# Sync-queue schedule of the position-bias skew writes and reads around the expert phase

A Trainium2 kernel in raw Bass, reviewed for correctness before it was run.

## The reference

~~~python
import numpy as np
import jax
import jax.numpy as jnp
def _softmax(x, axis=-1):
    return jax.nn.softmax(x, axis=axis)
def _gelu(x):
    return jax.nn.gelu(x, approximate=True)
def _silu(x):
    return jax.nn.silu(x)
def _sigmoid(x):
    return jax.nn.sigmoid(x)
def _layernorm(x, axis=-1, eps=1e-05):
    m = jnp.mean(x, axis=axis, keepdims=True)
    v = jnp.var(x, axis=axis, keepdims=True)
    return (x - m) / jnp.sqrt(v + eps)
def _scatter_add(tgt, idx, src, axis=0):
    return tgt.at[idx].add(src)
def _segment_sum(src, seg, n):
    return jax.ops.segment_sum(src, seg, n)
kernel_name = 'mk_prb_d1_jaxref_r8_ee417d'
def setup_inputs(seed: int=0):
    np.random.seed(seed)
    _w = jnp.asarray
    def _L0_attn_setup():
        import jax, jax.numpy as jnp
        import numpy as np
        import math
        B, T, E, H, DQ, NB, MAXLEN = (4, 128, 128, 16, 64, 10, 128)
        NEG = -1000000000.0
        def _attn_forward(X, Wq, bq, Wk, Wv, Wproj, bproj, Wr, br, b_nd):
            b, t, e = X.shape
            maxlen = b_nd.shape[1]
            nb = b_nd.shape[0]
            h = H
            dq = Wq.shape[1] // h
            Q = (X @ Wq + bq).reshape(b, t, h, dq).transpose(0, 2, 1, 3)
            K = (X @ Wk).reshape(b, t, h, dq).transpose(0, 2, 1, 3)
            V = (X @ Wv).reshape(b, t, h, dq).transpose(0, 2, 1, 3)
            R = (X @ Wr + br).reshape(b, t, h, nb).transpose(0, 2, 1, 3)
            d = jnp.arange(t)[:, None] - jnp.arange(t)[None, :]
            valid = (d >= 0) & (d < maxlen)
            bias = jnp.where(valid, 0.0, NEG).astype(jnp.float32)
            D_ntT = jnp.where(valid[None, :, :], b_nd[:, jnp.clip(d, 0, maxlen - 1)], 0.0)
            extra = jnp.einsum('bhtn,ntp->bhtp', R, D_ntT)
            logits = jnp.einsum('bhtd,bhpd->bhtp', Q, K) / math.sqrt(dq) + bias + extra
            W = jax.nn.softmax(logits, axis=-1)
            A = jnp.einsum('bhtp,bhpd->bhtd', W, V)
            A = A.transpose(0, 2, 1, 3).reshape(b, t, h * dq)
            return A @ Wproj + bproj
        key = jax.random.key(seed)
        k = jax.random.split(key, 10)
        X = jax.random.normal(k[0], (B, T, E), jnp.float32)
        Wq = jax.random.normal(k[1], (E, H * DQ), jnp.float32) * (0.1 / math.sqrt(E))
        bq = jnp.zeros((H * DQ,), jnp.float32)
        Wk = jax.random.normal(k[2], (E, H * DQ), jnp.float32) * (0.2 / math.sqrt(E))
        Wv = jax.random.normal(k[3], (E, H * DQ), jnp.float32) * (1.0 / math.sqrt(E))
        Wproj = jax.random.normal(k[4], (H * DQ, E), jnp.float32) * (1.0 / math.sqrt(H * DQ))
        bproj = jnp.zeros((E,), jnp.float32)
        Wr = jax.random.normal(k[5], (E, H * NB), jnp.float32) * (0.1 / math.sqrt(E))
        br = jnp.zeros((H * NB,), jnp.float32)
        b_nd = jax.random.normal(k[6], (NB, MAXLEN), jnp.float32) * 0.2
        return dict(X=X, Wq=Wq, bq=bq, Wk=Wk, Wv=Wv, Wproj=Wproj, bproj=bproj, Wr=Wr, br=br, b_nd=b_nd)
    _L0_attn_in = _L0_attn_setup()
    def _L0_ffn_setup():
        import jax, jax.numpy as jnp
        import numpy as np
        TOP_K = 2
        key = jax.random.key(seed)
        ks = jax.random.split(key, 6)
        B, T, H, E, F = (2, 256, 128, 8, 512)
        s = 0.02
        return {'hidden_states': jax.random.normal(ks[0], (B, T, H), dtype=jnp.float32), 'router_w': jax.random.normal(ks[1], (E, H), dtype=jnp.float32) * s, 'w1': jax.random.normal(ks[2], (E, F, H), dtype=jnp.float32) * s, 'b1': jax.random.normal(ks[3], (E, F), dtype=jnp.float32) * s, 'w2': jax.random.normal(ks[4], (E, H, F), dtype=jnp.float32) * s, 'b2': jax.random.normal(ks[5], (E, H), dtype=jnp.float32) * s}
    _L0_ffn_in = _L0_ffn_setup()
    _d = {'L0_attn_X': _L0_attn_in['X'], 'L0_attn_Wq': _L0_attn_in['Wq'], 'L0_attn_bq': _L0_attn_in['bq'], 'L0_attn_Wk': _L0_attn_in['Wk'], 'L0_attn_Wv': _L0_attn_in['Wv'], 'L0_attn_Wproj': _L0_attn_in['Wproj'], 'L0_attn_bproj': _L0_attn_in['bproj'], 'L0_attn_Wr': _L0_attn_in['Wr'], 'L0_attn_br': _L0_attn_in['br'], 'L0_attn_b_nd': _L0_attn_in['b_nd'], 'L0_ffn_router_w': _L0_ffn_in['router_w'], 'L0_ffn_w1': _L0_ffn_in['w1'], 'L0_ffn_b1': _L0_ffn_in['b1'], 'L0_ffn_w2': _L0_ffn_in['w2'], 'L0_ffn_b2': _L0_ffn_in['b2']}
    _x0 = _d['L0_attn_X']
    _d['L0_attn_X'] = jax.random.normal(jax.random.fold_in(jax.random.key(seed), 1), (32, 256, 128), dtype=_x0.dtype)
    del _x0
    return _d
def reference(L0_attn_X, L0_attn_Wq, L0_attn_bq, L0_attn_Wk, L0_attn_Wv, L0_attn_Wproj, L0_attn_bproj, L0_attn_Wr, L0_attn_br, L0_attn_b_nd, L0_ffn_router_w, L0_ffn_w1, L0_ffn_b1, L0_ffn_w2, L0_ffn_b2):
    def _L0_attn_ref(X, Wq, bq, Wk, Wv, Wproj, bproj, Wr, br, b_nd):
        import jax, jax.numpy as jnp
        import numpy as np
        import math
        B, T, E, H, DQ, NB, MAXLEN = (4, 128, 128, 16, 64, 10, 128)
        NEG = -1000000000.0
        def _attn_forward(X, Wq, bq, Wk, Wv, Wproj, bproj, Wr, br, b_nd):
            b, t, e = X.shape
            maxlen = b_nd.shape[1]
            nb = b_nd.shape[0]
            h = H
            dq = Wq.shape[1] // h
            Q = (X @ Wq + bq).reshape(b, t, h, dq).transpose(0, 2, 1, 3)
            K = (X @ Wk).reshape(b, t, h, dq).transpose(0, 2, 1, 3)
            V = (X @ Wv).reshape(b, t, h, dq).transpose(0, 2, 1, 3)
            R = (X @ Wr + br).reshape(b, t, h, nb).transpose(0, 2, 1, 3)
            d = jnp.arange(t)[:, None] - jnp.arange(t)[None, :]
            valid = (d >= 0) & (d < maxlen)
            bias = jnp.where(valid, 0.0, NEG).astype(jnp.float32)
            D_ntT = jnp.where(valid[None, :, :], b_nd[:, jnp.clip(d, 0, maxlen - 1)], 0.0)
            extra = jnp.einsum('bhtn,ntp->bhtp', R, D_ntT)
            logits = jnp.einsum('bhtd,bhpd->bhtp', Q, K) / math.sqrt(dq) + bias + extra
            W = jax.nn.softmax(logits, axis=-1)
            A = jnp.einsum('bhtp,bhpd->bhtd', W, V)
            A = A.transpose(0, 2, 1, 3).reshape(b, t, h * dq)
            return A @ Wproj + bproj
        return _attn_forward(X, Wq, bq, Wk, Wv, Wproj, bproj, Wr, br, b_nd)
    def _L0_ffn_ref(hidden_states, router_w, w1, b1, w2, b2):
        import jax, jax.numpy as jnp
        import numpy as np
        TOP_K = 2
        x = hidden_states
        router_logits = jnp.einsum('bth,eh->bte', x, router_w)
        topk_values, topk_indices = jax.lax.top_k(router_logits, TOP_K)
        topk_weights = jax.nn.softmax(topk_values.astype(jnp.float32), axis=-1).astype(x.dtype)
        h1 = jnp.einsum('bth,efh->btef', x, w1) + b1
        h1 = jax.nn.gelu(h1, approximate=False)
        expert_outputs = jnp.einsum('btef,ehf->bteh', h1, w2) + b2
        gather_idx = topk_indices[..., None]
        topk_expert_outputs = jnp.take_along_axis(expert_outputs, gather_idx, axis=2)
        mixed_output = jnp.sum(topk_expert_outputs * topk_weights[..., None], axis=2)
        return mixed_output
    x = L0_attn_X
    xn = _layernorm(x, axis=-1)
    x = x + _L0_attn_ref(xn, L0_attn_Wq, L0_attn_bq, L0_attn_Wk, L0_attn_Wv, L0_attn_Wproj, L0_attn_bproj, L0_attn_Wr, L0_attn_br, L0_attn_b_nd) + _L0_ffn_ref(xn, L0_ffn_router_w, L0_ffn_w1, L0_ffn_b1, L0_ffn_w2, L0_ffn_b2)
    return x
_drawn_inputs = setup_inputs
def setup_inputs(seed=0):
    import zlib
    import numpy as np
    out = dict(_drawn_inputs(seed))
    spreads = {'L0_attn_bq': (0.0, 0.8), 'L0_attn_bproj': (0.0, 0.1), 'L0_attn_br': (0.0, 0.8)}
    factors = {'L0_attn_Wq': 8.0,
     'L0_attn_Wk': 8.0,
     'L0_attn_Wr': 6.967,
     'L0_attn_b_nd': 4.653,
     'L0_ffn_b1': 8.0,
     'L0_ffn_b2': 3.954}
    for name, (base, spread) in spreads.items():
        noise = np.random.default_rng([zlib.crc32(name.encode()), seed]).standard_normal(out[name].shape)
        drawn = base * np.exp(spread * noise) if base else spread * noise
        out[name] = jnp.asarray(drawn.astype(out[name].dtype))
    for name, factor in factors.items():
        out[name] = (out[name] * factor).astype(out[name].dtype)
    return out
~~~

## The kernel before

This version passed the check below.

Parts that the change does not touch are left out, as marked.

~~~python
from contextlib import ExitStack
import concourse.bass as bass
from concourse import mybir
ALU = mybir.AluOpType
ACT = mybir.ActivationFunctionType
AX_X = mybir.AxisListType.X
F32 = mybir.dt.float32
F32R = mybir.dt.float32r
U32 = mybir.dt.uint32
I32 = mybir.dt.int32
P = 128
BANK = 512
NEG = -1.0e9
BIG = 3.0e38
EPS = 1e-5
def at(start, size):
    return slice(start, start + size) if isinstance(start, int) else bass.ds(start, size)
def here(i, h, heads, start):
    return heads if h >= 0 else i > start
def wait_from(engine, semaphore, value):
    if value > 0:
        engine.wait_ge(semaphore, value)
def build(nc, X, Wq, bq, Wk, Wv, Wproj, bproj, Wr, br, b_nd, router_w, w1, b1, w2, b2, out):
    B, T, E = X.shape
    NB, WIN = b_nd.shape
    H = Wr.shape[1] // NB
    DQ = Wq.shape[1] // H
    NX, FF, _ = w1.shape
    TILES = B * T // P
    PAIRS = H // 2
    QUADS = H // 4
    FC = FF // P
    BLOCKS = B * T // BANK
    PER = BANK // P
    TOP = 2
    ROWS = BANK // 2
    RT = ROWS // P
    STEPS = B * T // ROWS
    PLACES = (TOP * B * T - NX) // ROWS + NX
    SURE = TOP * B * T // ROWS
    HALF = B // 2 + 2
    GROUPS = H // PER
    RS = 3 * PER * NB
    RP = 2 * PER * NB
    SCALE = 1.0 / float(DQ) ** 0.5
    PB = 8
    LB = 4
    ROWS_AHEAD = 4
    WEIGHTS = 3
    XR = 2
    assert E == P and WIN == P and T == 2 * P and 2 * DQ == P and FC == 4 and NX == 8 and H == 16 and B == 32
    ctx = ExitStack()
    with ctx:
# ... lines 54 to 61 left out
        def sem(name):
            return ctx.enter_context(nc.semaphore(name))
# ... lines 64 to 218 left out
        ps = ctx.enter_context(nc.psum_tensor("ps", [P, 8, BANK], F32))
        ROW = 2 * P
        skew = nc.dram_tensor("skew", [2 * H * P * ROW], F32)
        x_place = nc.dram_tensor("x_place", [PLACES * ROWS + ROWS, E], F32)
        y_place = nc.dram_tensor("y_place", [PLACES * ROWS, E], F32)
        w1_d = nc.dram_tensor("w1_d", [NX, P, RAW1], F32)
        w2_d = nc.dram_tensor("w2_d", [NX, P, ROW2], F32)
# ... lines 226 to 332 left out
        H_BANK, Y_BANK, XB_BANK = (0, 1, 2, 3), (4, 5), (7, 6)
        S_BANK, PT_BANK, KEY_BANK, HEAD_BANK, MISC_BANK = ((0, 1), (2, 3)), 4, 5, 6, 7
        Q_MEAN_BANK, K_MEAN_BANK, V_MEAN_BANK, WR_MEAN_BANK = (0, 1), (2, 3), (0, 1), 7
        UNITS = [(0, 0, "v", 0, 0, 0), (0, 1, "g", 2, 1, 0), (0, 2, "r", 0, 0, 1), (0, 3, "g", 3, 0, 0),
# ... lines 337 to 339 left out
        START = [(kind, k, t, 0) for _, _, kind, k, t, ahead in UNITS if ahead]
        POSITIONS_OWN = [(g, t) for _, _, kind, g, t, ahead in UNITS if kind == "g" and not ahead]
        POSITIONS_DVE = [(g, t) for _, place, kind, g, t, _ in UNITS if kind == "g" and place == 1]
        POSITIONS_AHEAD = [(g, t) for _, _, kind, g, t, ahead in UNITS if kind == "g" and ahead]
        LAG = 2
        COUNT_AT = 2
        TURN_AT = {4 * i + d: 2 * i + (d == 2) for i in range(NX // 2) for d in (1, 2)}
        ALL, UNIT_AT, TURN_UNIT = list(START), {}, []
        for i in range(B):
            for d, place_at, kind, k, t, ahead in UNITS:
                if ahead and i + 1 == B:
                    continue
                UNIT_AT.setdefault((4 * i + d, place_at), []).append(len(ALL))
                ALL.append((kind, k, t, i + ahead))
                if (d, place_at) == (1, 1) and i == COUNT_AT:
                    UNIT_AT[4 * i + d, 2] = [len(ALL)]
                    ALL.append(("c", 0, 0, i))
                if (d, place_at) in ((1, 1), (2, 1)) and 4 * i + d in TURN_AT:
                    UNIT_AT[4 * i + d, 4 - d] = [len(ALL)]
                    TURN_UNIT.append(len(ALL))
                    ALL.append(("w", TURN_AT[4 * i + d], 0, i))
        DS = 4 * B
        MOVES = (2, 3, 3, 2)
        def moves_from(q):
            at_q = [q + n for n in range(DS - q) for _ in range(MOVES[(q + n) % QUADS])]
            return at_q[:TILES * TOP]
        spread_at, fetch_at = moves_from(4 * 4 + 1), moves_from(4 * HALF + 1)
        assert spread_at[-1] < 4 * HALF - 3 and fetch_at[-1] < DS - 3
        rows_at = [spread_at[4 * j] for j in range(TILES // 2)]
        block_at = [fetch_at[8 * n + 7] for n in range(BLOCKS)]
        def add_at(n, later):
            own = QUADS * (2 * n + 2) + 1 if n + 1 < BLOCKS else 0
            return max(block_at[n] + 1 + later, own)
        def moves_at(table, q):
            return [m for m, at_q in enumerate(table) if at_q == q]
        def unit_taken(engine, n):
            kind, k, t, seq = ALL[n]
            if kind == "v":
                engine.wait_ge(val_made, 4 * seq + (2 * k + t + 1))
            elif kind == "r":
                engine.wait_ge(r_copied, seq + 1)
            elif kind == "g":
                engine.wait_ge(g_made[2 * k + t], seq + 1)
            elif kind == "w":
                engine.wait_ge(w_made, k + 1)
            else:
                engine.wait_ge(counts_taken, 1)
        block = ctx.enter_context(nc.Block())
        @block.sync
        def _(sp):
            x_v = X.rearrange("b (u p) e -> p (b u) e", p=P)
            def load_x(q):
                sp.dma_start(acc[:, 16 * q:16 * q + 16, :], x_v[:, 16 * q:16 * q + 16, :]).then_inc(x_in[q], 16)
            sp.dma_start(rw_r[:, :], router_w).then_inc(small_in, 16)
            sp.dma_start(b_r[:, :], b_nd).then_inc(small_in, 16)
            sp.dma_start(b1_r[:, :], b1.rearrange("e (c f) -> (e c) f", c=FC)).then_inc(small_in, 16)
            load_x(0)
            sp.dma_start(br_row[:, :], br.partition_broadcast(1)).then_inc(wr_in, 16)
            sp.dma_start(wr_r[:, :], Wr).then_inc(wr_in, 16)
            load_x(1)
            sp.dma_start(bq_row[:, :], bq.partition_broadcast(1)).then_inc(wq_in, 16)
            sp.dma_start(wqk_r[:, 0, :], Wq).then_inc(wq_in, 16)
            load_x(2)
            load_x(3)
            sp.dma_start(wqk_r[:, 1, :], Wk).then_inc(wk_in, 16)
            sp.dma_start(wv_r[:, :], Wv).then_inc(wv_in, 16)
            sp.wait_ge(fill_made, 1)
            sp.dma_start(skew_rows(0, 0, H, P, P, ROW),
                         fill[:, :].unsqueeze(1).broadcast_to([P, H, P])).then_inc(filled, 16)
            def write_unit(i, g, t):
                sp.wait_ge(g_made[2 * g + t], i + 1)
                wait_from(sp, skew_in[2 * g + t], i * 16)
                src = gst[:, 2 * (g % 2) + t, :].rearrange("p (h j) -> p h j", h=PER)
                sp.dma_start(skew_rows(t, PER * g, PER, 0, P, ROW), src).then_inc(skew_out[t], 16)
                if t == 1:
                    sp.dma_start(skew_rows(t, PER * g, PER, P, P, ROW), src).then_inc(skew_out[t], 16)
            def read_unit(i, g, t):
                sp.wait_ge(skew_out[t], (i * GROUPS + g + 1) * 16 * (t + 1))
                wait_from(sp, logit_made, i * PAIRS + 2 * (g + 1) - PAIRS)
                dst, src = extra[:, PER * g:PER * g + PER, t * P:(t + 1) * P], skew_rows(t, PER * g, PER, P - 1, P, ROW - 1)
                sp.dma_start(dst, src).then_inc(skew_in[2 * g + t], 16)
            def positions(i, units):
                for n, (g, t) in enumerate(units):
                    write_unit(i, g, t)
                    if n > 0:
                        read_unit(i, *units[n - 1])
                read_unit(i, *units[-1])
            def spread_weights(seq):
                par = seq % 2
                sp.wait_ge(r_low, seq + 1)
                for u in range(2 * GROUPS):
                    wait_from(sp, g_made[u], seq - 1)
                for s, part in enumerate((r_hi, r_hi, r_lo)):
                    for a in range(2):
                        sp.dma_start(rT[par][s * PER * NB:(s + 1) * PER * NB, :, a, :].bitcast(F32),
                                     part[a * PER * NB:(a + 1) * PER * NB, :].bitcast(F32).rearrange("p (k q) -> p k q", q=T)
                                     ).then_inc(r_in[par], 16)
            out_v = out.rearrange("b (u p) e -> p (b u) e", p=P)
            def store(n):
                sp.wait_ge(added, 2 * TOP * (n + 1))
                sp.wait_ge(attn_added, QUADS * (2 * n + 2))
                sp.dma_start(out_v[:, PER * n:PER * n + PER, :], acc[:, PER * n:PER * n + PER, :]).then_inc(out_done, 16)
            zeros = zero[:, :].unsqueeze(1).broadcast_to([P, RT, E])
            zero_v = x_place[:, :].rearrange("(n p r) e -> n p r e", p=P, r=RT)
            def zero_block(n):
                sp.dma_start(zero_v[n, :, :, :], zeros).then_inc(zeroed, 16)
            def zero_pads(experts_of):
                sp.wait_ge(owner_made, 1)
                for e in experts_of:
                    row = sp.value_load(pad_row[0:1, e:e + 1], min_val=0, max_val=PLACES * ROWS)
                    sp.dma_start(x_place[bass.ds(row, ROWS), :].rearrange("(p r) e -> p r e", r=RT), zeros).then_inc(zeroed, 16)
            def fetch_rows(n):
                wait_from(sp, spread[n % XR], n // XR * 128)
                sp.dma_start(xrow[:, n % XR, :, :], x_v[:, PER * n:PER * n + PER, :]).then_inc(xrow_in[n % XR], 16)
            def load_turn(e):
                if e >= 2:
                    sp.wait_ge(misc_psum, TURN_UNIT[e - 2] + 1)
                sp.dma_start(w_raw[:, e % 2, :].rearrange("f (c h) -> f c h", c=FC),
                             w1[e, :, :].rearrange("(c f) h -> f c h", c=FC)).then_inc(w_in[e % 2], 16)
            def store_turn(e):
                sp.wait_ge(w_made, e + 1)
                sp.dma_start(w1_d[e, :, 0:FF], w_turned[:, e % 2, :]).then_inc(w_out[e % 2], 16)
            def others(q):
                if q - 1 in TURN_AT:
                    store_turn(TURN_AT[q - 1])
                    if TURN_AT[q - 1] + 2 < NX:
                        load_turn(TURN_AT[q - 1] + 2)
                for n in range(SURE, PLACES):
                    if (n - SURE) // 2 == q:
                        zero_block(n)
                if 13 <= q < 17:
                    zero_pads(range(2 * (q - 13), 2 * (q - 12)))
                for n in range(BLOCKS):
                    if rows_at[2 * n] - 2 == q:
                        fetch_rows(n)
                    if block_at[n] + 4 == q:
                        store(n)
            def sequence(i, more=True):
                others(4 * i)
                write_unit(i, *POSITIONS_OWN[0])
                write_unit(i, *POSITIONS_OWN[1])
                if more:
                    spread_weights(i + 1)
                read_unit(i, *POSITIONS_OWN[0])
                read_unit(i, *POSITIONS_OWN[1])
                others(4 * i + 1)
                if i == HALF - 1:
                    first_rows(1)
                positions(i, POSITIONS_OWN[2:])
                others(4 * i + 2)
                if i == HALF - 1:
                    first_rows(2)
                if more:
                    positions(i + 1, POSITIONS_AHEAD[:2])
                    others(4 * i + 3)
                    if i == HALF - 1:
                        first_rows(3)
                    positions(i + 1, POSITIONS_AHEAD[2:])
                else:
                    others(4 * i + 3)
            spread_weights(0)
            sp.dma_start(w2_raw[:, :, :], w2.rearrange("e h f -> h e f")).then_inc(w2_in, 16)
            sp.dma_start(wproj[:, :, :], Wproj.rearrange("(k d) e -> d k e", d=P)).then_inc(proj_in, 16)
            sp.dma_start(bproj_bc[:, :], bproj.partition_broadcast(P)).then_inc(bproj_in, 16)
            sp.wait_ge(filled, 16)
            write_unit(0, *POSITIONS_AHEAD[0])
            sp.wait_ge(w2_psum, NX)
            read_unit(0, *POSITIONS_AHEAD[0])
            positions(0, POSITIONS_AHEAD[1:])
            sp.wait_ge(w2_made, NX)
            sp.dma_start(w2_d[:, :, 0:FF].rearrange("e p c -> p e c"), w2t[:, :, :]).then_inc(w2_put, 16)
            load_turn(0)
            load_turn(1)
            sp.wait_ge(small_made, 3)
            sp.dma_start(w1_d[:, :, FF:RAW1].rearrange("e p c -> p e c"),
                         b1T[:, :].rearrange("p (e c) -> p e c", c=FC)).then_inc(biases_put, 16)
            sp.dma_start(w2_d[:, :, FF:ROW2].rearrange("e p c -> p e c"), b2.partition_broadcast(P)).then_inc(biases_put, 16)
            sp.wait_ge(zero_made, 1)
            expert = {}
            def first_weights(b):
                g = b % WEIGHTS
                wait_from(sp, w1_low, b - WEIGHTS + 1)
                e = expert[b] = sp.value_load(owner[0:1, b:b + 1], min_val=0, max_val=NX - 1)
                sp.dma_start(w1raw[:, g, :], w1_d[bass.ds(e, 1), :, :].rearrange("a p c -> p (a c)")
                             ).then_inc(w1raw_in[g], 16)
            def second_weights(b):
                g = b % WEIGHTS
                wait_from(sp, y_made, b - WEIGHTS + 1)
                sp.dma_start(w2b[:, g, :], w2_d[bass.ds(expert[b], 1), :, :].rearrange("a p c -> p (a c)")
                             ).then_inc(w2b_in[g], 16)
            xp_v = x_place[:, :].rearrange("(u p) e -> p u e", p=P)
            yp_v = y_place[:, :].rearrange("(u p) e -> p u e", p=P)
            def block_rows(b, v):
                wait_from(sp, xb_psum, b - (ROWS_AHEAD - 1))
                sp.dma_start(placed[:, v, 0:RT, :], xp_v[:, RT * b:RT * b + RT, :]).then_inc(rows_in[v], 16)
            def block_out(b, u):
                sp.wait_ge(y_made, b + 1)
                sp.dma_start(yp_v[:, RT * b:RT * b + RT, :], yrow[:, u, :, :]).then_inc(y_out[u], 16)
            def experts(b, u, v):
                if b + WEIGHTS < PLACES:
                    first_weights(b + WEIGHTS)
                if b + 3 < PLACES:
                    block_rows(b + 3, (v + 3) % ROWS_AHEAD)
                if b + 1 < PLACES:
                    second_weights(b + 1)
                if b > 0:
                    block_out(b - 1, 1 - u)
            def first_rows(d):
                if d == 1:
                    for u in range(2):
                        sp.wait_ge(w_out[u], NX // 2 * 16)
                    sp.wait_ge(biases_put, 32)
                    sp.wait_ge(w2_put, 16)
                    for n in range(XR):
                        sp.wait_ge(spread[n], TILES * TOP // XR * 16)
                    first_weights(0)
                    block_rows(0, 0)
                elif d == 2:
                    first_weights(1)
                    block_rows(1, 1)
                else:
                    second_weights(0)
                    first_weights(2)
                    block_rows(2, 2)
            for i in range(HALF):
                sequence(i)
            for b in range(PLACES):
                experts(b, b % 2, b % ROWS_AHEAD)
            block_out(PLACES - 1, (PLACES - 1) % 2)
            for i in range(HALF, B):
                sequence(i, i + 1 < B)
            for n in range(BLOCKS):
                if block_at[n] + 4 >= DS:
                    store(n)
            sp.wait_ge(out_done, 16 * BLOCKS)
        XN_DVE = (5, 6, 8, 9, 11, 12, 14, 15)
        def xn_ready(engine, k):
            dve_blocks = sum(1 for b in XN_DVE if b <= k)
            if k in XN_DVE:
                engine.wait_ge(xn_dve, dve_blocks)
            else:
                engine.wait_ge(xn_pool, k + 1 - dve_blocks)
        @block.gpsimd
        def _(pool):
            nc.gpsimd.memset(ident[:, :], 0.0).then_inc(const_made, 1)
            nc.gpsimd.memset(flip[:, :], 0.0).then_inc(const_made, 1)
            nc.gpsimd.memset(ones[:, :], 1.0).then_inc(const_made, 1)
            nc.gpsimd.memset(minus[:, :], -1.0).then_inc(const_made, 1)
            pool.wait_ge(const_made, 4)
            nc.gpsimd.affine_select(out=ident[:, :], in_=ident[:, :], compare_op=ALU.not_equal, fill=1.0, base=0,
                                    pattern=[[-1, P]], channel_multiplier=1).then_inc(const_made, 1)
            nc.gpsimd.affine_select(out=flip[:, :], in_=flip[:, :], compare_op=ALU.not_equal, fill=1.0, base=1 - P,
                                    pattern=[[1, P]], channel_multiplier=1).then_inc(const_made, 1)
            nc.gpsimd.memset(rwT[:, :], 0.0).then_inc(rwT_zero, 1)
            nc.gpsimd.memset(fill[:, :], -NEG).then_inc(fill_made, 1)
            for t in (pick_hi, pick_lo):
                nc.gpsimd.memset(t[:, :, :], 0.0).then_inc(pick_zero, 1)
            nc.gpsimd.memset(group[:, :, :, :], 0.0).then_inc(pick_zero, 1)
            pool.wait_ge(pick_zero, 3)
            nc.gpsimd.affine_select(out=pick_hi[:, :, :], in_=pick_hi[:, :, :], compare_op=ALU.not_equal, fill=1.0, base=0,
                                    pattern=[[0, RS // NB], [-1, NB]], channel_multiplier=1).then_inc(pick_zero, 1)
            nc.gpsimd.affine_select(out=pick_lo[:, :, :], in_=pick_lo[:, :, :], compare_op=ALU.not_equal, fill=1.0, base=0,
                                    pattern=[[0, RS // NB], [-1, NB]], channel_multiplier=1).then_inc(pick_zero, 1)
            nc.gpsimd.affine_select(out=group[:, :, :, :], in_=group[:, :, :, :], compare_op=ALU.not_equal, fill=1.0, base=0,
                                    pattern=[[0, 3], [-1, PER], [0, NB]], channel_multiplier=1).then_inc(pick_made, 1)
            pool.wait_ge(pick_zero, 5)
            nc.gpsimd.memset(pick_hi[:, PER:2 * PER, :], 0.0).then_inc(pick_made, 1)
            nc.gpsimd.memset(pick_lo[:, 0:PER, :], 0.0).then_inc(pick_made, 1)
            nc.gpsimd.memset(pick_lo[:, 2 * PER:, :], 0.0).then_inc(pick_made, 1)
            nc.gpsimd.memset(zero[:, :], 0.0).then_inc(zero_made, 1)
            nc.gpsimd.memset(one[:, :], 1.0).then_inc(mask_made, 1)
            nc.gpsimd.memset(upto[:, :], 1.0).then_inc(mask_made, 1)
            nc.gpsimd.memset(keep[:, :], 1.0).then_inc(mask_made, 1)
            pool.wait_ge(mask_made, 3)
            nc.gpsimd.affine_select(out=upto[:, :], in_=upto[:, :], compare_op=ALU.is_ge, fill=0.0, base=0,
                                    pattern=[[-1, P]], channel_multiplier=1).then_inc(mask_made, 1)
            nc.gpsimd.affine_select(out=keep[:, P:2 * P], in_=keep[:, P:2 * P], compare_op=ALU.is_gt, fill=0.0, base=0,
                                    pattern=[[-1, P]], channel_multiplier=1).then_inc(mask_made, 1)
            nc.gpsimd.affine_select(out=keep[:, 2 * P:], in_=keep[:, 2 * P:], compare_op=ALU.is_ge, fill=0.0, base=0,
                                    pattern=[[1, P]], channel_multiplier=-1).then_inc(mask_made, 1)
            for e in range(NX):
                nc.gpsimd.memset(rank[:, e:e + 1], float(NX - e)).then_inc(scan_const, 1)
            nc.gpsimd.iota(numi[:, :], [[1, PLACES]], base=0, channel_multiplier=0).then_inc(scan_const, 1)
            nc.gpsimd.affine_select(out=lower[:, :], in_=ones[:, :], compare_op=ALU.is_gt, fill=0.0, base=0,
                                    pattern=[[1, P]], channel_multiplier=-1).then_inc(scan_const, 1)
            def norm_block(k):
                wait_from(pool, xnT_psum, k - 2)
                for n in range(PER):
                    ins = nc.gpsimd.tensor_scalar(xn[:, k % 3, n, :], acc[:, PER * k + n, :],
                                                  mean[:, PER * k + n:PER * k + n + 1],
                                                  rstd[:, PER * k + n:PER * k + n + 1],
                                                  ALU.subtract, ALU.mult)
                ins.then_inc(xn_pool, 1)
            def split_q(i, par):
                nc.gpsimd.tensor_tensor(xq[:, :], xnT[:, i * T:i * T + T], one[:, :].broadcast_to([P, T]),
                                        ALU.add).then_inc(xq_plain, 1)
                pool.wait_ge(xq_plain, i + 1)
                nc.gpsimd.tensor_copy(xq_hi[:, par, :], xq[:, :]).then_inc(xq_made, 1)
                pool.wait_ge(xq_made, 2 * i + 1)
                nc.gpsimd.tensor_tensor(xq_lo[:, par, :], xq[:, :], xq_hi[:, par, :].bitcast(F32),
                                        ALU.subtract).then_inc(xq_made, 1)
            def round_weights(seq):
                pool.wait_ge(r_copied, seq + 1)
                if seq > 0:
                    pool.wait_ge(r_in[(seq - 1) % 2], (seq + 1) // 2 * 96)
                nc.gpsimd.tensor_copy(r_hi[:, :], r_raw[:, :]).then_inc(r_high, 1)
                pool.wait_ge(r_high, seq + 1)
                nc.gpsimd.tensor_tensor(r_lo[:, :], r_raw[:, :], r_hi[:, :].bitcast(F32), ALU.subtract).then_inc(r_low, 1)
            pool.wait_ge(rstd_ready, 1)
            norm_block(0)
            norm_block(1)
            pool.wait_ge(xnT_made, 1)
            split_q(0, 0)
            norm_block(2)
            round_weights(0)
            norm_block(3)
            pool.wait_ge(rstd_ready, 2)
            norm_block(4)
            norm_block(7)
            pool.wait_ge(wv_centred, 2)
            nc.gpsimd.tensor_scalar(wv_hi[:, :], wv_r[:, :], 1.0, 1.0, ALU.mult, ALU.mult).then_inc(wv_split, 1)
            norm_block(10)
            norm_block(13)
            pool.wait_ge(wv_split, 1)
            nc.gpsimd.tensor_tensor(wv_lo[:, :], wv_r[:, :], wv_hi[:, :].bitcast(F32), ALU.subtract).then_inc(wv_split, 1)
            pool.wait_ge(xn_dve, len(XN_DVE))
            def add_bias(k):
                if k == 0:
                    pool.wait_ge(bproj_in, 16)
                x = acc[:, PER * k:PER * k + PER, :]
                nc.gpsimd.tensor_tensor(x, x, bproj_bc[:, :].unsqueeze(1).broadcast_to([P, PER, E]),
                                        ALU.add).then_inc(bproj_added, 1)
            table_x = x_place[:, :]
            table_y = y_place[:, :]
            def spread_row(m):
                n, tile, k = m // (PER * TOP), m // TOP, m % TOP
                if m == 0:
                    pool.wait_ge(route, 2)
                    pool.wait_ge(zeroed, (PLACES - SURE + NX) * 16)
                if m % 4 == 0:
                    pool.wait_ge(xrow_made, m // 4 + 1)
                nc.gpsimd.indirect_dma_start(table_x, bass.IndirectOffsetOnAxis(place[:, tile, k:k + 1], 0),
                                             xrow[:, n % XR, tile % PER, :], None).then_inc(spread[n % XR], 16)
            def fetch_row(m):
                n, t, k = m // (PER * TOP), m // TOP % PER, m % TOP
                if m == 0:
                    pool.wait_ge(y_out[0], (PLACES + 1) // 2 * 16)
                    pool.wait_ge(y_out[1], PLACES // 2 * 16)
                if m % (PER * TOP) == 0:
                    wait_from(pool, added, 2 * TOP * (n - 1))
                nc.gpsimd.indirect_dma_start(yget[:, n % 2, t, k, :], None, table_y,
# ... lines 691 to 704 left out
            def sequence(i, par, start, heads=True, more=True):
                for d in range(QUADS if heads else LAG):
                    if d == 0 and heads and more:
                        wait_from(pool, s_psum, i * PAIRS)
# ... lines 709 to 728 left out
            for i in range(B):
                if i == HALF:
                    for b in range(PLACES):
                        split_weights(b, b % 2)
# ... lines 733 to 735 left out
        def _(act):
# ... lines 737 to 763 left out
            def weights(count, seq):
                act.wait_ge(misc_psum, count + 1)
                wait_from(act, r_low, seq)
                nc.scalar.copy(r_raw[:, :], ps[0:RP, MISC_BANK, :]).then_inc(r_copied, 1)
            def positions(count, seq, g, t):
                act.wait_ge(misc_psum, count + 1)
                wait_from(act, skew_out[t], (seq * GROUPS + g - 1) * 16 * (t + 1))
# ... lines 771 to 775 left out
            def unit(n):
# ... lines 777 to 781 left out
                elif kind == "w":
                    turned_weights(n, k)
                elif kind == "g" and (n < len(START) or (k, t) not in POSITIONS_DVE):
                    positions(n, seq, k, t)
            def keys(i, pair):
                act.wait_ge(key_psum, i * PAIRS + pair + 1)
# ... lines 788 to 790 left out
            def exponentials(i, pair, t):
                cols = slice(t * P, (t + 1) * P)
                act.wait_ge(logit0_made if t == 0 else logit_made, i * PAIRS + pair + 1)
                if t == 0:
                    wait_from(act, pT_psum, i * PAIRS + pair + 1 - PB // 2)
# ... lines 796 to 806 left out
            def sequence(i, start, heads=True, more=True):
                def units(d, place):
                    for n in UNIT_AT.get((4 * i + d, place), []):
                        unit(n)
                for d in range(QUADS if heads else LAG):
                    to_come = heads and (d + 1 < QUADS or more)
                    later = (i, 2 * (d + 1)) if d + 1 < QUADS else (i + 1, 0)
                    units(d, 0)
                    if to_come:
# ... lines 816 to 833 left out
            def experts(b, u):
                if b + 1 < PLACES:
                    if b == 0:
                        act.wait_ge(skew_out[1], (HALF * GROUPS + 1) * 32)
                    high_part(b + 1, 1 - u)
                for c in range(FC):
# ... lines 840 to 858 left out
            for k in range(4, BLOCKS):
                turned(k)
                if k % 4 == 1:
                    turned_logits(k // 4 - 1)
                if 0 < k - 4 < len(START):
                    unit(k - 4)
                if 7 <= k < 11:
# ... lines 866 to 872 left out
            for i in range(B):
                if i == HALF:
                    high_part(0, 0)
                    for b in range(PLACES):
# ... lines 877 to 880 left out
        def _(dve):
# ... lines 882 to 1083 left out
            def bias_sums(i, pair):
# ... lines 1085 to 1087 left out
                for t in range(2):
# ... lines 1089 to 1093 left out
                    for n in range(2):
                        h = 2 * pair + n
                        ins = nc.vector.tensor_tensor_reduce(
                            out=logit[:, h % LB, cols], in0=ps[:, b + n, cols], in1=extra[:, h, cols],
                            scale=1.0, scalar=BIG, op0=ALU.add, op1=ALU.min, accum_out=low[:, h % LB, t:t + 1])
                    ins.then_inc(logit0_made if t == 0 else logit_made, 1)
            def positions(n):
                _, g, t, seq = ALL[n]
                dve.wait_ge(misc_psum, n + 1)
# ... lines 1103 to 1109 left out
            def sequence(i, start, heads=True, more=True):
                for d in range(QUADS if heads else LAG):
                    q = QUADS * i + d
                    if here(i, d - 1, heads, start):
                        inverses(i, d - 1)
                    if heads:
# ... lines 1116 to 1118 left out
                        for n in UNIT_AT.get((q, 1), []):
                            if ALL[n][0] == "g":
                                positions(n)
                    if here(i, d - 1, heads, start):
                        copy_probs(i, 2 * (d - 1))
# ... lines 1124 to 1141 left out
            def add_heads(i, quad):
                dve.wait_ge(out_psum, i * QUADS + (quad + 1))
                wait_from(dve, attn_added, i * QUADS + quad)
                seq = i if quad >= 0 else i - 1
                dve.wait_ge(bproj_added, seq // 2 + 1)
                for later in range(TOP):
# ... lines 1148 to 1167 left out
            def low_x(b, u):
                dve.wait_ge(xb_high, b + 1)
                if b == 1:
                    dve.wait_ge(skew_out[1], (HALF * GROUPS + 1) * 32)
                wait_from(dve, hid_psum, (b - 1) * FC)
                nc.vector.tensor_tensor(xb_lo[u][:, :], ps[:, XB_BANK[u], 0:ROWS], xb_hi[u][:, :].bitcast(F32),
# ... lines 1174 to 1180 left out
            def experts(b, u, k):
                if b + 1 < PLACES:
                    low_x(b + 1, 1 - u)
                if b > 0:
                    block_y(b - 1, 1 - u, k if u == 1 else k - 1)
            for i in range(B):
                if i == HALF:
                    low_x(0, 0)
                    for b in range(PLACES):
# ... lines 1190 to 1199 left out
        def _(pe):
# ... lines 1201 to 1206 left out
            def column_sums(bank, weights, bias):
                cols = BANK if bank != WR_MEAN_BANK else H * NB
                mm = nc.tensor.matmul(ps[:, bank, 0:cols], ones[:, :], weights, start=True, stop=bias is None)
                if bias is not None:
# ... lines 1211 to 1244 left out
            def turn_x(b, v, turn):
                if b == 1:
                    pe.wait_ge(attn_added, HALF * QUADS - 2)
                pe.wait_ge(rows_in[v], 16 * turn + 16)
                wait_from(pe, xb_low, b - 1)
# ... lines 1250 to 1270 left out
            def experts(b, u, k, v, turn):
# ... lines 1272 to 1274 left out
                if b > 0:
                    expert_out(b - 1, 1 - u, k if u == 1 else k - 1)
            def unit(count):
                kind, n, tile, seq = ALL[count]
# ... lines 1279 to 1294 left out
                elif kind == "c":
                    pe.wait_ge(tally_made, 1)
                    nc.tensor.matmul(ps[:, MISC_BANK, 0:NX], lower[:, :], tally[:, :], start=True, stop=True)
                    mm = nc.tensor.matmul(ps[:, MISC_BANK, NX:2 * NX], ones[:, :], tally[:, :], start=True, stop=True)
                else:
                    pe.wait_ge(r_in[par], (seq // 2 + 1) * 96)
                    mm = nc.tensor.matmul(ps[:, MISC_BANK, :], rT[par][:, n // 2, n % 2, tile * P:(tile + 1) * P], basis[:, :],
# ... lines 1302 to 1333 left out
            def values(i, quad):
# ... lines 1335 to 1340 left out
                for pair in range(2):
                    for s in range(2):
                        q = slice(pair * T, (pair + 1) * T) if s == 0 else slice(pair * T + P, (pair + 1) * T)
                        p = slice(0, T) if s == 0 else slice(T, 3 * P)
                        for n in range(2):
                            hh = 4 * quad + 2 * pair + n
# ... lines 1347 to 1360 left out
            def sequence(i, start, heads=True, more=True):
                for d in range(QUADS if heads else LAG):
                    to_come = heads and (d + 1 < QUADS or more)
                    later = (i, 2 * (d + 1)) if d + 1 < QUADS else (i + 1, 0)
                    if to_come:
                        keys(*later)
# ... lines 1367 to 1413 left out
            for k in range(4, BLOCKS):
                turn(k)
                if k % 4 == 1:
                    router(k // 4 - 1)
                if 0 < k - 4 < len(START):
                    unit_taken(pe, k - 5)
                    unit(k - 4)
# ... lines 1421 to 1437 left out
            for i in range(B):
                if i == HALF:
                    unit_taken(pe, UNIT_AT[QUADS * HALF, 0][0] - 1)
                    turn_x(0, 0, 0)
                    pe.wait_ge(logit_made, HALF * PAIRS)
                    pe.wait_ge(pT_made, HALF * PAIRS - 2)
                    pe.wait_ge(key_made, HALF * PAIRS + 2)
                    for b in range(PLACES):
                        experts(b, b % 2, b // 2, b % ROWS_AHEAD, b // ROWS_AHEAD)
# ... lines 1447 to 1450 left out
_INS = ['L0_attn_X', 'L0_attn_Wq', 'L0_attn_bq', 'L0_attn_Wk', 'L0_attn_Wv', 'L0_attn_Wproj', 'L0_attn_bproj',
        'L0_attn_Wr', 'L0_attn_br', 'L0_attn_b_nd', 'L0_ffn_router_w', 'L0_ffn_w1', 'L0_ffn_b1', 'L0_ffn_w2', 'L0_ffn_b2']
_OUTS = [((32, 256, 128), 'float32')]
def kernel(**inputs):
# ... lines 1455 to 1460 left out
    for name in _INS:
        a = _np.ascontiguousarray(inputs[name])
        arrays[f"in_{name}_dram"] = a
        args.append(nc.dram_tensor(f"in_{name}_dram", a.shape, _mybir.dt.from_np(a.dtype), kind="ExternalInput").ap())
    for i, (shape, dtype) in enumerate(_OUTS):
        dt = _mybir.dt.from_np(_np.dtype(dtype))
        args.append(nc.dram_tensor(f"out_{i}_dram", shape, dt, kind="ExternalOutput").ap())
    build(nc, *args)
    r = _run(nc, [arrays], core_ids=[0])
    got = tuple(r.results[0][f"out_{i}_dram"] for i in range(len(_OUTS)))
    return got[0]
~~~

## The change

At the hand-over from attention step HALF-1 to the expert phase, the sync engine used to interleave skew writes and read-backs for the last look-ahead position units of step HALF. The new version issues only the writes there, so the queue reaches the expert loop without waiting for each DRAM round trip. The matching read-backs into `extra` are issued one per trip in the first expert blocks. The data is not needed until attention step HALF resumes after the experts.

~~~diff
--- before.py
+++ after.py
@@ -493,9 +493,13 @@
                     positions(i + 1, POSITIONS_AHEAD[:2])
                     others(4 * i + 3)
                     if i == HALF - 1:
                         first_rows(3)
-                    positions(i + 1, POSITIONS_AHEAD[2:])
+                    if i == HALF - 1:
+                        for g, t in POSITIONS_AHEAD[2:]:
+                            write_unit(HALF, g, t)
+                    else:
+                        positions(i + 1, POSITIONS_AHEAD[2:])
                 else:
                     others(4 * i + 3)
             spread_weights(0)
             sp.dma_start(w2_raw[:, :, :], w2.rearrange("e h f -> h e f")).then_inc(w2_in, 16)
@@ -541,8 +545,10 @@
                 if b + 3 < PLACES:
                     block_rows(b + 3, (v + 3) % ROWS_AHEAD)
                 if b + 1 < PLACES:
                     second_weights(b + 1)
+                if b < len(POSITIONS_AHEAD) - 2:
+                    read_unit(HALF, *POSITIONS_AHEAD[2 + b])
                 if b > 0:
                     block_out(b - 1, 1 - u)
             def first_rows(d):
                 if d == 1:
~~~

## The check

The check is the build for the chip, then a run in the instruction-level simulator with its race detector on. The run must end, and the outputs must be finite and agree with the reference within bounds. The ways it can end:

A. it passes
B. a data race: two accesses to the same memory (SBUF, PSUM or DRAM) that nothing orders, a PSUM bank conflict among them
C. a semaphore race: a wait that different increments can meet, or an increment or clear that is not ordered with a wait and can change what the wait sees
D. deadlock or hang: instructions wait on each other for ever, whether the build finds the cycle, the simulator stops, or the run times out
E. NaN or inf turns up in an output or on the way
F. wrong values: finite, but they differ from the reference by more than the check allows
G. a read of memory that was never written or still holds another tile's data, or an access out of bounds
H. the build refuses the kernel: no space, an operand or instruction that the hardware rules do not allow, or a check of the builder such as low-precision accumulation
I. the chip stops the program with an error

## The review, before the run

**Which units move.** `skew_out[t]` thresholds count groups in order for each t. `UNITS` shows own units (2,1) then (3,0), so (2,0) must already be an ahead unit. That makes own (2,1),(3,0),(3,1) and ahead (0,0),(0,1),(1,0),(1,1),(2,0). The middle of `UNITS` is not shown, so this order is inferred, but the old lag-one pattern also needs t to alternate. `POSITIONS_AHEAD[2:]` is then (1,0),(1,1),(2,0), and the new reads run at b = 0, 1, 2. Writes and reads still match one to one.

**`skew_out[t]`, the place that deserves the least trust.** There is one semaphore per t, shared by all four groups. The old order was W(1,0), W(1,1), R(1,0), W(2,0), R(1,1), R(2,0). R(1,0) waited for `skew_out[0]` before W(2,0) was issued, so one t=0 write was in flight at a time.

The new order is W(1,0), W(1,1), W(2,0), with the reads later. B = 32 gives HALF = 18 and GROUPS = 4. Before these writes `skew_out[0]` stands at 73*16 = 1168. W(1,0) takes it to 1184 and W(2,0) to 1200. R(1,0) waits for (72+1+1)*16 = 1184.

Two DMAs can now supply those increments. Each adds its 16 in parts as its engines finish, and DMAs on one queue do not complete in order (the Trainium skill, "DMA: Bandwidth & Descriptors"). Reaching 1184 therefore does not prove that (1,0) has landed.

**Whether something else orders W(1,0) before W(2,0).**
- `write_unit(HALF, 2, 0)` waits for `g_made[4]` and for `skew_in[4]` of the previous step. Neither concerns the (1,0) write.
- The ACT copy for (2,0) waits for `(seq * GROUPS + g - 1) * 16 * (t + 1)` = 73*16, which is group 0 only.
- W(1,1) waits for `g_made[3]` and an old `skew_in[3]`.
- `skew_in[2]` for step HALF comes from R(1,0) itself.

No visible edge exists. In time, W(1,0) has probably landed long before b = 0, so values would come out right, but that is timing and not order.

**Other waits on that semaphore.**
- R(1,1) needs 74*32 on `skew_out[1]`. (0,1) was read back in `positions(i + 1, POSITIONS_AHEAD[:2])`, so only the two DMAs of (1,1) are outstanding and the wait asks for both.
- R(2,0) needs 75*16 = 1200, which is the full total.
- ACT and DVE wait for `(HALF * GROUPS + 1) * 32` on `skew_out[1]`. (0,1) is confirmed before W(1,1), so this stays sound.

**Staging `gst`.** (1,0) uses slot 2, (1,1) slot 3, (2,0) slot 0. Slot 0 was last read by W(0,0), which was confirmed. Safe.

**`extra`.** `read_unit` keeps its wait on `logit_made`: at least HALF*8-4 for g=1 and HALF*8-2 for g=2. These come from step HALF-1, before DVE enters the experts. Groups 1 and 2 are next consumed after the experts. `extra` already had to survive that phase, so no new overlap with expert buffers appears.

**DRAM `skew`.** Writes still wait for the previous read of the same unit through `skew_in`. Different groups cover different heads.

**Deadlock.** The moved reads wait only for DMAs already issued and for logits that do not need the experts. Nothing visible in the expert loop needs `skew_in` for these units.

**Build, shapes, numerics.** The DMAs, access patterns and sizes are unchanged. PLACES is 71, so b = 0..2 exists. No arithmetic changes.

**Closing.** The rest of the code keeps to one outstanding DMA per semaphore or waits for the full sum: `x_in[q]` is split by q, `w1raw_in[g]` and `rows_in[v]` by slot, and `zeroed` is awaited in total. The changed schedule breaks that rule at one wait. A checker of semaphore order should report it before any value differs. It may instead surface as a race on `skew`, or pass if only arrival order is followed.

A 0.20, B 0.10, C 0.62, D 0.03, E 0.01, F 0.02, G 0.01, H 0.005, I 0.005

Forecast: C

## The result

The version failed with a semaphore race.

~~~text
SemaphoreRace: SP (I-1663) waits for semaphore $214 skew_out0 >= 1184, which can be met by SP (I-1633) (incremented it to 1184) and also by SP (I-1640) (incremented it to 1200): on hardware the wait may pass after either.
~~~

## The repair

A later version passed the same check. Against the failing version:

~~~diff
--- before.py
+++ after.py
@@ -489,20 +489,20 @@
                 others(4 * i + 2)
                 if i == HALF - 1:
                     first_rows(2)
                 if more:
                     positions(i + 1, POSITIONS_AHEAD[:2])
                     others(4 * i + 3)
                     if i == HALF - 1:
                         first_rows(3)
                     if i == HALF - 1:
-                        for g, t in POSITIONS_AHEAD[2:]:
-                            write_unit(HALF, g, t)
+                        write_unit(HALF, *POSITIONS_AHEAD[2])
+                        write_unit(HALF, *POSITIONS_AHEAD[3])
                     else:
                         positions(i + 1, POSITIONS_AHEAD[2:])
                 else:
                     others(4 * i + 3)
             spread_weights(0)
             sp.dma_start(w2_raw[:, :, :], w2.rearrange("e h f -> h e f")).then_inc(w2_in, 16)
             sp.dma_start(wproj[:, :, :], Wproj.rearrange("(k d) e -> d k e", d=P)).then_inc(proj_in, 16)
             sp.dma_start(bproj_bc[:, :], bproj.partition_broadcast(P)).then_inc(bproj_in, 16)
             sp.wait_ge(filled, 16)
@@ -540,20 +540,24 @@
                 sp.wait_ge(y_made, b + 1)
                 sp.dma_start(yp_v[:, RT * b:RT * b + RT, :], yrow[:, u, :, :]).then_inc(y_out[u], 16)
             def experts(b, u, v):
                 if b + WEIGHTS < PLACES:
                     first_weights(b + WEIGHTS)
                 if b + 3 < PLACES:
                     block_rows(b + 3, (v + 3) % ROWS_AHEAD)
                 if b + 1 < PLACES:
                     second_weights(b + 1)
-                if b < len(POSITIONS_AHEAD) - 2:
-                    read_unit(HALF, *POSITIONS_AHEAD[2 + b])
+                if b == 0:
+                    read_unit(HALF, *POSITIONS_AHEAD[2])
+                    write_unit(HALF, *POSITIONS_AHEAD[4])
+                if b == 1:
+                    read_unit(HALF, *POSITIONS_AHEAD[3])
+                    read_unit(HALF, *POSITIONS_AHEAD[4])
                 if b > 0:
                     block_out(b - 1, 1 - u)
             def first_rows(d):
                 if d == 1:
                     for u in range(2):
                         sp.wait_ge(w_out[u], NX // 2 * 16)
                     sp.wait_ge(biases_put, 32)
                     sp.wait_ge(w2_put, 16)
                     for n in range(XR):
~~~

## Which parts matter

Each of these was run through the same check:

- only the part of the repair at lines 498 to 499 (from `for g, t in POSITIONS_AHEAD[2:]:`) of the failing version: deadlocked ("DeadlockException: Deadlock detected! / simulate(): machine quiescent with 6 timeline(s) still parked — deadlock: /   core 0 I-14948: parked on SemWait { wait: SyncWait { sync_type: semaphore, id: 180, ant_name: Some("y_out1"), wait_mode: sem_ge_imm, wait_value: Some(16), wait_reg: None }, receive_overhead_ns: 7 }")
- only the part of the repair at lines 549 to 550 (from `if b < len(POSITIONS_AHEAD) - 2:`) of the failing version: failed with a semaphore race, as before

## Why

**The fault.** Both t=0 units of the hand-over are written before the first of them is read back. The new lines are `for g, t in POSITIONS_AHEAD[2:]:` and `write_unit(HALF, g, t)`, with the reads moved to `if b < len(POSITIONS_AHEAD) - 2:` in `experts`.

**The arithmetic.** All four groups of one t share `skew_out[t]`. The wait in `read_unit` is `(i * GROUPS + g + 1) * 16 * (t + 1)`. With HALF = 18 and GROUPS = 4, the value 1184 is (72 + 1 + 1) * 16, so the waiter in the message is the read of unit (1,0) in step HALF.

The semaphore stands at 73 * 16 = 1168 after group 0. The write of (1,0) raises it to 1184 and the write of (2,0) to 1200, the two values named in the message. That `POSITIONS_AHEAD[2:]` is (1,0), (1,1), (2,0) is partly inferred, since the middle of `UNITS` is left out, but the two values fit it.

**Why nothing orders them.** In SP order the failing version issues write (1,0), write (1,1) and write (2,0), and later, at b = 0, waits for 1184. When that wait is checked, no earlier SP wait has confirmed either of the two DMAs that raise `skew_out[0]`, so both can still be outstanding.

The write of (2,0) waits for `g_made[4]` and for `skew_in[4]`. Neither depends on the write of (1,0) having landed. The old `positions` placed the read of (1,0), and so its wait, before the write of (2,0).

**What the repair does.** At the hand-over it issues only `POSITIONS_AHEAD[2]` and `POSITIONS_AHEAD[3]`. At b = 0 it issues `read_unit(HALF, *POSITIONS_AHEAD[2])` and only then `write_unit(HALF, *POSITIONS_AHEAD[4])`. SP has passed the wait for 1184 before the second t=0 write exists, so only one DMA can satisfy it. This is a real ordering and not a way of quieting the check.

**What the partial runs decide.** The repair is one move of a write, split over two places, and both are needed.
- With only the hand-over part, write (2,0) is removed and issued nowhere. SP reaches b = 2 in `experts`, where `read_unit` of (2,0) waits for 75 * 16 = 1200. The only write that would supply it before that point is gone.
- In that trip `block_out(b - 1, 1 - u)`, here `block_out(1, 1)`, stands after the read in SP's order. It is the first DMA to raise `y_out[1]`. An instruction parked on `y_out1` for 16 therefore waits for a DMA behind SP's own parked wait, which agrees with the printed deadlock. The code of that parked instruction is left out above, and five further timelines are not printed.
- With only the `experts` part, all three writes still go out at the hand-over. Two t=0 writes still precede the wait for 1184, and the check reports a semaphore race as before.

**Lines with nothing to do with it.** `read_unit(HALF, *POSITIONS_AHEAD[3])` at b = 1 is where it already was. The read of (2,0) moves from b = 2 to b = 1; by the argument above, leaving it at b = 2 should also serve (not run). The t=1 unit is sound: its wait for 74 * 32 asks for the sum of both its DMAs, with no other t=1 DMA outstanding.

**Not settled.** No run shows whether the values of the failing version would have been right.

## On a chip

It can do harm on a chip: the Trainium skill's page "DMA: Bandwidth & Descriptors" states that each participating engine of a DMA adds its own share to the semaphore, and that two DMAs sharing one can satisfy a wait before the first has fully landed. The read of (1,0) could then carry old `skew` bytes into `extra`. Block 0's weight work between write and read makes that unlikely but does not exclude it; no chip run is shown.

## The review in hindsight

The review named the fault and its letter. The deciding step was to write out old and new issue order for one t and put numbers on them: "W(1,0) takes it to 1184 and W(2,0) to 1200. R(1,0) waits for (72+1+1)*16 = 1184." The message shows exactly these values.

It then looked for an edge that might still order the two writes. It went through `g_made`, `skew_in` and the ACT wait `(seq * GROUPS + g - 1) * 16 * (t + 1)`, and found that the last covers group 0 only. That left no visible edge for a pass by hidden ordering, though parts of the code are left out.

It also separated the t=1 wait, which asks for the total of both its DMAs, from the t=0 wait, which asks for a partial total. The unit order was marked as inferred, and the tool's numbers agree with it.

## What to carry to other kernels

When reads are delayed behind a batch of writes, list for each semaphore the DMAs outstanding at each wait. If several are outstanding and a wait asks for more than is already confirmed but less than the total they can bring the semaphore to, increments of more than one DMA can meet it. Ways to look at are waiting for the first before issuing the second, waiting for the full sum, or giving each in-flight transfer its own semaphore. When moving an issue later, remove it in the old place and add it in the new one together: here either half alone failed, one with a deadlock and one again with a semaphore race.
